# A change to a kernel

A Trainium2 kernel in raw Bass. Each change is traced through the code before it is run; then its result is given, and at the end why.

## The inputs

The reference program's inputs, by name, type and shape:

~~~text
x: float32 [64, 128, 160]
ctx_2048: float32 [64, 77, 256]
fside_S_0: float32 [128]
L0_xattn_a1_wq: float32 [160, 1280]
L0_xattn_a1_wk: float32 [160, 1280]
L0_xattn_a1_wv: float32 [160, 1280]
L0_xattn_a1_wo: float32 [1280, 160]
L0_xattn_a1_bo: float32 [160]
L0_xattn_a2_wq: float32 [160, 1280]
L0_xattn_a2_wk: float32 [256, 1280]
L0_xattn_a2_wv: float32 [256, 1280]
L0_xattn_a2_wo: float32 [1280, 160]
L0_xattn_a2_bo: float32 [160]
L0_xattn_ff_w1: float32 [160, 1280]
L0_xattn_ff_b1: float32 [1280]
L0_xattn_ff_w2: float32 [640, 160]
L0_xattn_ff_b2: float32 [160]
L0_xattn_ln1_g: float32 [160]
L0_xattn_ln1_b: float32 [160]
L0_xattn_ln2_g: float32 [160]
L0_xattn_ln2_b: float32 [160]
L0_xattn_ln3_g: float32 [160]
L0_xattn_ln3_b: float32 [160]
L1_xattn_W_q: float32 [160, 160]
L1_xattn_W_k: float32 [256, 160]
L1_xattn_W_v: float32 [256, 160]
L1_xattn_W_k_ip: float32 [256, 160]
L1_xattn_W_v_ip: float32 [256, 160]
L1_xattn_W_out: float32 [160, 160]
L1_xattn_b_out: float32 [160]
~~~

## The kernel

This version passes the check below. Parts that the changes do not touch are left out, as marked.

~~~python
import concourse.bass as bass
from concourse import mybir
from contextlib import ExitStack
def xattn_program(nc: bass.Bass, D, out: bass.AP):
    fp32 = mybir.dt.float32
    f32r = mybir.dt.float32r
    ALU = mybir.AluOpType
    ACT = mybir.ActivationFunctionType
    AX = mybir.AxisListType.X
    x_dram, ctx_dram = D["x"], D["ctx_2048"]
    B, N, C = x_dram.shape
    T, E = ctx_dram.shape[1:]
    H, DH = 20, 64
    INNER = H * DH
    FF = 4 * C
    GB = 4
    GROUPS = B // GB
    NP = H // 2
    HB = GB // 2
    HT = HB * 128
    U0 = NP * 2
    M = C - 128
    NIP = 4
    TT = T - NIP
    TS = T + NIP + 1
    D1 = C // H
    GS = TT + NIP + 1
# ... lines 28 to 30 left out
    SCALE0, SCALE1 = DH ** -0.5, D1 ** -0.5
    SEM_SCALE, EPS_LN, EPS_L2 = 0.5, 1e-5, 1e-12
    K0 = [N, T]
    NL0 = 2 * U0
# ... lines 35 to 41 left out
    Q1_SLOT = [62, 73]
    PREP_SLOT = [23, 30]
# ... lines 44 to 50 stand in the diff
    FIRST_L0_SLOT = list(range(STEP - NL0, STEP))
    FIRST_NORM_SLOT = {(0, 0): 8, (0, 1): 22, (1, 0): 33, (1, 1): 43, (2, 0): 53}
    VIP_SLOT = 58
    K1_SLOT = (53, 58)
    PT_LAG, PV_LAG, OUT_LAG = 1, 2, 3
# ... lines 56 to 61 left out
    ctx = ExitStack()
    with ctx:
        def sb(name, shape, dt=fp32):
            return ctx.enter_context(nc.sbuf_tensor(name, shape, dt))
# ... lines 66 to 88 left out
        bias = sb("bias", [128, 4, C])
# ... lines 90 to 92 left out
        is_ip = sb("is_ip", [TS, 1])
        not_ip = sb("not_ip", [TS, 1])
# ... lines 95 to 101 left out
        cin, gl = shared[0:TS, :, :], shared[:, :, :]
        cT = sb("cT", [128, 2, 2, GB * TS], f32r)
        cipT = sb("cipT", [128, 2, GB * NIP])
        cst = sb("cst", [TS, 4, HB])
        nx = sb("nx", [128, HB, 256])
        nT = sb("nT", [128, 3, 3, HT], f32r)
        st6 = sb("st6", [128, HB, 6])
# ... lines 109 to 117 stand in the diff
        mx = sb("mx", [128, 2, 4])
        sums = sb("sums", [128, 2, 4])
# ... lines 120 to 126 left out
        q1_hi = sb("q1_hi", [128, 2, HT], f32r)
        q1_lo = sb("q1_lo", [128, 2, HT], f32r)
        q1st_full = sb("q1st", [128, 2 * W1 * HT], f32r)
        q1st = q1st_full[0:96, :].rearrange("p (h w n) -> p h w n", h=2, w=W1)
        k1_hi = sb("k1_hi", [128, 2, GB, T], f32r)
        k1_lo = sb("k1_lo", [128, 2, GB, T], f32r)
        k1st = sb("k1st", [96, W1, GB, T], f32r)
        kbd = sb("kbd", [96, 3, 4, T], f32r)
        vbd_sb = sb("vbd_sb", [H * NIP, 2, H, D1])
        gv = sb("gv", [TT, 2, NP, GV])
        sip = sb("sip", [128, 2, H, NIP])
# ... lines 138 to 143 left out
        o1T = sb("o1T", [128, 256])
        own16 = r20[:, 0, 0:16]
# ... lines 146 to 152 stand in the diff
            return ctx.enter_context(nc.semaphore(name))
        wo_in = sem("wo_in")
        plain_in = sem("plain_in")
        setup_pool = sem("setup_pool")
        early_in = sem("early_in")
        x_first = sem("x_first")
        ln_in = sem("ln_in")
# ... lines 160 to 166 stand in the diff
                 vc_slice[:, :, :, :, :].rearrange("p i c h n -> p (i c h n)")[:, 0:INNER]]
        def rest_of(w):
            return [(w[128:C, :], M * r, M * r + M) for r in range(4)]
        def own_parts(name, tiles, raw, rem_raw):
            w = D[name]
            return [([(w[0:128, :], 0, 128)], tiles[0][:, :], tiles[1][:, :], raw, []),
                    (rest_of(w), tiles[2][:, :], None, rem_raw, [])]
        def context_part(name, tile, raw):
            return ([(D[name].rearrange("(c k) n -> k c n", k=128), 0, 128)], tile[:, :, 0, :], tile[:, :, 1, :],
                    raw.rearrange("p (c n) -> p c n", c=2), [])
        def copied_to(j):
            return q_split[1, :, :, j, :].rearrange("p k n -> k p n"), terms[j].rearrange("k (p n) -> k p n", n=128)
        SPLITS = (own_parts("L0_xattn_a1_wk", w_k0, SE[:, 0:3, :].rearrange("p a b -> p (a b)")[:, 0:INNER], plain_row[:, 0:INNER])
                  + own_parts("L0_xattn_a1_wv", w_v0, later[:, 0, :], later[:, 1, :]))
# ... lines 181 to 186 stand in the diff
        SPLITS += own_parts("L0_xattn_ff_w1", w_1, later[:, 0, :], later[:, 1, :])
        q_raw = keys_row[:, 0:2 * INNER].rearrange("p (j n) -> p j n", j=2)
# ... lines 189 to 201 left out
        for k, w in enumerate(("L0_xattn_a1_bo", "L0_xattn_a2_bo", "L0_xattn_ff_b2", "L1_xattn_b_out")):
            EARLY.append((bias[:, k, :], D[w].partition_broadcast(128)))
        EARLY.append((b_1[:, :], D["L0_xattn_ff_b1"].rearrange("(t p) -> p t", p=128)))
        EARLY.append((fside[:, :], D["fside_S_0"].rearrange("(p a) -> p a", a=1)))
        with nc.Block() as block:
            @block.sync
            def _(sp):
# ... lines 209 to 213 left out
                sp.dma_start(q_raw[:, 0, :], w[0:128, :]).then_inc(raw_in["q"], 16)
                for src, p0, p1 in rest_of(w):
                    sp.dma_start(q_raw[p0:p1, 1, :], src).then_inc(raw_in["q"], 16)
            @block.scalar
            def _(act):
                for dst, src in EARLY[0:2]:
                    act.dma_start(dst, src, allow_slow_non_contiguous=True).then_inc(ln_in, 16)
# ... lines 221 to 227 stand in the diff
                steps = [0]
                def done(ins):
                    steps[0] += 1
                    ins.then_inc(setup_pool, 1)
                    pool.wait_ge(setup_pool, steps[0])
# ... lines 233 to 235 left out
                done(g.memset(cin[:, :, :], 0.0))
                done(g.memset(ident[:, :], 0.0))
                done(g.affine_select(out=ident[:, :], in_=ident[:, :], compare_op=ALU.not_equal, fill=1.0,
                                     base=0, pattern=[[-1, 128]], channel_multiplier=1))
                done(g.memset(is_ip[:, :], 1.0))
                done(g.affine_select(out=is_ip[:, :], in_=is_ip[:, :], compare_op=ALU.is_ge, fill=0.0,
                                     base=-T, pattern=[[0, 1]], channel_multiplier=1))
                done(g.tensor_scalar(not_ip[:, :], is_ip[:, :], -1.0, 1.0, ALU.mult, ALU.add))
                done(g.memset(own16, 1.0))
                done(g.affine_select(out=own16, in_=own16, compare_op=ALU.is_ge, fill=0.0,
                                     base=0, pattern=[[-D1, 16]], channel_multiplier=1))
                done(g.affine_select(out=own16, in_=own16, compare_op=ALU.is_ge, fill=0.0,
                                     base=D1 - 1, pattern=[[D1, 16]], channel_multiplier=-1))
                done(g.tensor_tensor(head_of_row[:, :], own16[:, 0:4], own16[:, 4:8], ALU.add))
                done(g.tensor_tensor(head_of_row[:, :], head_of_row[:, :], own16[:, 8:12], ALU.add))
                done(g.tensor_tensor(head_of_row[:, :], head_of_row[:, :], own16[:, 12:16], ALU.add))
                done(g.memset(own_head, 1.0))
                done(g.affine_select(out=own_head, in_=own_head, compare_op=ALU.is_ge, fill=0.0,
                                     base=0, pattern=[[-NIP, H], [0, D1]], channel_multiplier=1))
                done(g.affine_select(out=own_head, in_=own_head, compare_op=ALU.is_ge, fill=0.0,
                                     base=NIP - 1, pattern=[[NIP, H], [0, D1]], channel_multiplier=-1))
                pk = pick[:, :, :].rearrange("p b (h n) -> p b h n", n=NIP)
# ... lines 258 to 264 stand in the diff
                 "qk_done", "kc_done", "kc_dve", "v_done",
                 "s_done", "mx_done", "sip_in", "exp_done", "sum_done", "p_done", "pt_done", "pts_done", "pv_done", "rs_done", "rr_done",
# ... lines 267 to 275 left out
        names += ["split_high", "split_done"]
        S = {n: sem(n) for n in names}
        SLICED = [("q", lambda name: name[0] == "qk"),
                  ("kc", lambda name: name[0] == "kc"),
                  ("vc", lambda name: name[0] == "v" and 2 * name[2] >= U0)]
        def l1_slots(g):
            return L1_SLOT if g < GROUPS - 1 else LAST_L1_SLOT
        UNIT_AT = {}
# ... lines 284 to 400 left out
        UNITS = [UNIT_AT[t] for t in sorted(UNIT_AT)]
        def l1_count(g, k):
            return GB * W1 * g + k + 1
        def pv_read(place):
            layer, g, n = UNITS[place]
            return (S["ots_done"], NL0 * g + n + 1) if layer == "l0" else (S["on_done"], l1_count(g, n))
        with nc.Block() as block:
            def wait_gv_used(engine, g, b):
                g0, b0 = divmod(GB * g + b - 2, GB)
                if g0 >= 0:
                    engine.wait_ge(S["pv_done"], PLACE[("l1", g0, W1 * b0 + W1 - 1)] + 1)
            @block.sync
            def _(sp):
# ... lines 414 to 424 left out
                def load_x(g, h):
                    g0, h0 = divmod(2 * g + h - 3, 2)
                    if g0 >= 0:
                        sp.wait_ge(S["down_added"], NTH[("down", g0, h0)])
# ... lines 429 to 449 left out
                def load_split(i):
                    if i >= 10:
                        sp.wait_ge(S["kc_made"], NP)
                    elif i == 5:
                        sp.wait_ge(S["q_made"], NP)
                    else:
                        sp.wait_ge(S["split_done"], 2)
                    for src, p0, p1 in SPLITS[i][0]:
                        sp.dma_start(SPLITS[i][3][p0:p1], src).then_inc(split_in[i], 16)
                def load_raw(kind):
                    sp.wait_ge(S["split_done"], 4 if kind == "kc" else 10)
                    w = D["L0_xattn_a2_wk" if kind == "kc" else "L0_xattn_a2_wv"]
                    for c, raw in enumerate(kc_raw if kind == "kc" else vc_raw):
                        sp.dma_start(raw, w[128 * c:128 * c + 128, :]).then_inc(raw_in[kind], 16)
# ... lines 464 to 466 left out
                for t in range(FIRST, LAST):
# ... lines 468 to 472 left out
                    for i in splits_at(t - 1):
                        if SPLITS[i][4]:
                            sp.wait_ge(S["split_done"], i + 1)
# ... lines 476 to 487 left out
                    if t == PLAIN_SLOT:
                        sp.wait_ge(S["vc_made"], NP // 2)
                        for dst, src in PLAIN[2:]:
                            sp.dma_start(dst, src, allow_slow_non_contiguous=True).then_inc(plain_in, 16)
                    for kind, g, h, w in stacks_at(t):
                        r, row = (0, 32 * w) if w < 4 else (1, 96)
                        if kind == "q1":
                            sp.wait_ge(S["q1_done"], 2 * g + h + 1)
                            if g > 0:
                                sp.wait_ge(S["s_done"], PLACE[("l1", g - 1, W1 * (HB * h + HB) - 1)] + 1)
# ... lines 498 to 517 left out
            def _(pe):
                mm = nc.tensor.matmul
# ... lines 520 to 559 left out
                def job(name):
# ... lines 561 to 564 left out
                    if name == AFTER_SPLITS:
                        pe.wait_ge(S["split_done"], len(SPLITS))
# ... lines 567 to 579 left out
                    elif kind == "qk":
# ... lines 581 to 583 left out
                        if (g, i) == (0, 0):
                            pe.wait_ge(S["split_done"], 2)
# ... lines 586 to 595 left out
                    elif kind == "v":
# ... lines 597 to 599 left out
                        elif (g, i) == (0, 0):
                            pe.wait_ge(S["split_done"], 4)
# ... lines 602 to 653 left out
                    elif kind == "y":
                        pe.wait_ge(S["o1T_done"], GB * g + i + 1)
                        mm(ps[:, 0:C], o1T[:, 0:128], w_out[:, :], start=True, stop=False)
                        last = mm(ps[:, 0:C], o1T[:, 128:256], w_rest[:, :], start=False, stop=True)
                    last.then_inc(S["job_full"], 1)
                def wo(g, n):
                    m, p = NL0 * g + n, n % NP
                    if m == 0:
                        pe.wait_ge(wo_in, 16)
                    if m == U0:
# ... lines 664 to 667 left out
                    for b in range(HB):
                        last = mm(PW[:, C * b:C * b + C], OTs[:, n % 2, 128 * b:128 * b + 128], w_o[n // U0][:, p, :],
                                  start=(p == 0 and b == 0), stop=(p == NP - 1), skip_group_check=True)
# ... lines 671 to 699 stand in the diff
                    place, (layer, g, n) = PLACE[u], u
                    if layer == "l0":
                        pe.wait_ge(S["p_done"], NL0 * g + n + 1)
                    else:
                        pe.wait_ge(S["exp_done"], place + 1)
                    if place >= 1:
                        pe.wait_ge(S["pts_done"], place)
                    J = K0[n // U0] if layer == "l0" else TT
                    for i in range(4):
                        last = tr(PT[0:J, 128 * i:128 * i + 128], SE[:, place % 4, J * i:J * i + J], ident[:, :])
                    last.then_inc(S["pt_done"], 1)
                def probs_v(u):
                    place, (layer, g, n) = PLACE[u], u
# ... lines 713 to 716 left out
                    if layer == "l0":
                        pe.wait_ge(S["v_done"], (NL0 * g + n) // 2 + 1)
# ... lines 719 to 727 stand in the diff
                            pe.wait_ge(S["gv_done"], NTH[("ctx1", g, b)])
                            pe.wait_ge(S["gram_done"], NTH[("ctx1", g, b)])
                        for i in range(4):
                            off = D1 * (i % 2)
                            last = mm(PV[:, GV * i + off:GV * i + off + GS + D1],
                                      PTs[0:TT, place % 3, 128 * i:128 * i + 128],
                                      gv[:, b % 2, 2 * w + i // 2, off:off + GS + D1], start=True, stop=True)
                    last.then_inc(S["pv_done"], 1)
# ... lines 736 to 755 stand in the diff
                        if name[0] != "v":
                            job(name)
            @block.scalar
            def _(act):
                a_ = nc.scalar.activation
# ... lines 761 to 763 left out
                def job(name):
                    kind, g, i = name[0], name[1], name[-1]
                    if kind == "cT":
                        w = HB * TS
                        a_(cT[:, :, 0, w * i:w * i + w], take(name)[:, 0:2 * w].rearrange("p (c n) -> p c n", c=2),
                           ACT.Copy).then_inc(S["cT_act"], 1)
                    elif kind == "xT":
                        a_(nT[:, nT_of(name[2], i), 0:2, :].rearrange("p r n -> p (r n)"), take(name)[:, :], ACT.Copy)\
# ... lines 772 to 790 stand in the diff
                        if (g, i) == (0, 0):
                            act.wait_ge(early_in, 16 * (len(EARLY) - 2))
                        if NTH[name] > 2:
                            act.wait_ge(S["h_done"], NTH[name] - 2)
                        a_(gl[:, NTH[name] % 2, :], ps[:, 0:HT], ACT.Gelu, bias=b_1[:, F + t:F + t + 1])\
                            .then_inc(S["gelu_done"], 1)
                    elif kind == "q1":
# ... lines 798 to 801 left out
                        a_(q1_hi[:, :, :].rearrange("p r n -> p (r n)"), ps[:, :], ACT.Copy, scale=SCALE1)\
                            .then_inc(S["q1_hi"], 1)
                    elif kind == "k1":
# ... lines 805 to 809 left out
                        a_(k1_hi[:, r, :, TT:T], ps[:, GB * TS:GB * TS + GB * NIP].rearrange("p (b t) -> p b t", t=NIP),
                           ACT.Copy).then_inc(S["k1_hi"], 1)
# ... lines 812 to 818 left out
                    elif kind == "ipT":
                        a_(ipTs[:, :], take(name)[0:H * NIP, 0:128], ACT.Copy).then_inc(S["ipT_done"], 1)
                    elif kind == "oT1":
                        a_(o1T[:, :], take(name)[:, 0:256], ACT.Copy).then_inc(S["o1T_done"], 1)
                def ot_out(u):
# ... lines 824 to 828 left out
                    a_(OTs[:, n % 2, :], PVS[place % len(PVS)][:, 0:HT], ACT.Copy).then_inc(S["ots_done"], 1)
                def pt_out(u):
                    place, (layer, g, n) = PLACE[u], u
# ... lines 832 to 834 left out
                    J = K0[n // U0] if layer == "l0" else TT
                    a_(PTs[0:J, place % 3, :], PT[0:J, :], ACT.Copy).then_inc(S["pts_done"], 1)
                def exp(u):
                    place, (layer, g, n) = PLACE[u], u
                    act.wait_ge(S["mx_done"], place + 1)
                    if place >= 4:
                        act.wait_ge(S["pt_done"], place - 3)
# ... lines 842 to 853 stand in the diff
                    if g + h:
                        act.wait_ge(S["c_dve"], HB * (2 * g + h))
                    for b in range(HB):
                        if g + h + b:
                            act.wait_ge(S["c_sq"], HB * (2 * g + h) + b)
                        a_(csq, cin[:, b, :], ACT.Square, accum_out=cst[:, 0, b:b + 1]).then_inc(S["c_sq"], 1)
# ... lines 860 to 866 stand in the diff
                    if kind == "vc" and i == 0:
                        act.wait_ge(copied, 16 * 3)
                    if i >= n:
                        act.wait_ge(S["job_full"], JOB[NAME_OF[(kind, i - n)]] + 1)
                        if made_in_slot(kind, i % n, i - 1):
# ... lines 872 to 878 stand in the diff
                            last = a_(tile[:, c, 0, :], whole[:, c0:c0 + w], ACT.Copy)
                        last.then_inc(S[f"{kind}_high"], 1)
                for t in range(FIRST, LAST):
                    for u in outputs_at(t):
                        if u[0] == "l0":
                            ot_out(u)
                    if t in UNIT_AT:
                        exp(UNIT_AT[t])
                    for name in qk_at(t):
                        job(name)
                    if t - PT_LAG in UNIT_AT:
                        pt_out(UNIT_AT[t - PT_LAG])
                    for g, b, part in tails_at(t):
                        if part == 3:
                            act.wait_ge(S["sip_done"], GB * g + b + 1)
                            e = sip[:, b % 2, :, :]
                            a_(e, e, ACT.Exp).then_inc(S["sipe_done"], 1)
# ... lines 896 to 904 left out
            def _(dve):
# ... lines 906 to 966 left out
                def job(name):
                    kind, g, i = name[0], name[1], name[-1]
                    if kind == "cT":
                        ps = take(name)
                        dve.wait_ge(S["cT_act"], 2 * g + i + 1)
                        w = HB * TS
                        ps = ps[:, 0:2 * w].rearrange("p (c n) -> p c n", c=2)
                        v.tensor_tensor(cT[:, :, 1, w * i:w * i + w], ps, cT[:, :, 0, w * i:w * i + w].bitcast(fp32),
                                        ALU.subtract)
                        for c in range(2):
                            last = v.tensor_copy(cipT[:, c, HB * NIP * i:HB * NIP * (i + 1)].rearrange("p (b n) -> p b n", n=NIP),
                                                 ps[:, c, :].rearrange("p (b t) -> p b t", t=TS)[:, :, TT:T])
                        last.then_inc(S["cT_dve"], 1)
                    elif kind == "xT":
                        ps, n = take(name), nT_of(name[2], i)
                        dve.wait_ge(S["nT_act"], NORM[name[1:]] + 1)
                        v.tensor_tensor(nT[:, n, 2, :], ps[:, 0:HT], nT[:, n, 0, :].bitcast(fp32), ALU.subtract)
                        v.tensor_tensor(nT[64:128, n, 1, :], ps[64:128, HT:2 * HT], nT[64:128, n, 1, :].bitcast(fp32),
                                        ALU.subtract).then_inc(S["nT_dve"], 1)
# ... lines 986 to 998 stand in the diff
                                      ps[0:J, :].rearrange("p (b h d) -> p b h d", b=HB, h=4)).then_inc(S["v_done"], 1)
                    elif kind == "ff":
# ... lines 1001 to 1003 left out
                        v.scalar_tensor_tensor(hT[:, t, :], ps[:, HT:2 * HT], b_1[:, t:t + 1],
                                               gl[:, NTH[name] % 2, :], ALU.add, ALU.mult).then_inc(S["h_done"], 1)
# ... lines 1006 to 1012 left out
                    elif kind == "k1":
# ... lines 1014 to 1017 left out
                        v.tensor_tensor(k1_lo[:, r, :, TT:T],
                                        ps[:, GB * TS:GB * TS + GB * NIP].rearrange("p (b t) -> p b t", t=NIP),
                                        k1_hi[:, r, :, TT:T].bitcast(fp32), ALU.subtract).then_inc(S["k1_done"], 1)
                    elif kind == "q1":
                        ps = take(name)
                        dve.wait_ge(S["q1_hi"], 2 * g + i + 1)
                        v.scalar_tensor_tensor(q1_lo[:, :, :].rearrange("p r n -> p (r n)"), ps[:, :], SCALE1,
                                               q1_hi[:, :, :].rearrange("p r n -> p (r n)").bitcast(fp32),
                                               ALU.mult, ALU.subtract).then_inc(S["q1_done"], 1)
                    elif kind == "vip":
                        v.tensor_copy(vip_sb[:, :], take(name)[0:GB * NIP, 0:C]).then_inc(S["vip_done"], 1)
                    elif kind == "ctx1":
# ... lines 1030 to 1032 left out
                        for h in range(2):
                            v.tensor_copy(gv[:, i % 2, :, (D1 + GS) * h:(D1 + GS) * h + D1],
                                          ps[0:TT, TS:TS + C].rearrange("p (q h d) -> p q h d", h=2, d=D1)[:, :, h, :])
                        v.tensor_tensor(vbd_sb[:, i % 2, :, :],
                                        ps[0:H * NIP, TS + C:TS + 2 * C].rearrange("p (h d) -> p h d", d=D1),
                                        own_head, ALU.mult).then_inc(S["gv_done"], 1)
# ... lines 1039 to 1045 left out
                def block_out(g, n):
                    dve.wait_ge(S["wo_done"], NL0 * g + n + 1)
                    dve.wait_ge(S["bias_added"], NORM[(g, n // U0, n // NP % 2)] + 1)
                    x = x_of(g, n // NP % 2)
                    v.tensor_tensor(x, PW[:, 0:HB * C].rearrange("p (b c) -> p b c", c=C), x, ALU.add)\
                        .then_inc(S["x_done"], 1)
# ... lines 1052 to 1061 stand in the diff
                        v.tensor_copy(sip[:, b % 2, 4 * w:4 * w + 4, :], sc[:, :, TT:T]).then_inc(S["sip_in"], 1)
                def prob_sums(u):
                    place, (layer, g, n) = PLACE[u], u
                    m, J = NL0 * g + n, K0[n // U0]
                    dve.wait_ge(S["exp_done"], place + 1)
                    v.tensor_reduce(sums[:, n % 2, :], SE[:, place % 4, 0:4 * J].rearrange("p (i j) -> p i j", j=J), AX, ALU.add)\
# ... lines 1068 to 1072 left out
                def unit_out(u):
                    place, (layer, g, n) = PLACE[u], u
                    PV, j = PVS[place % len(PVS)], l1_count(g, n)
# ... lines 1076 to 1079 left out
                    v.reciprocal(r.unsqueeze(2), o[:, :, D1 + T:D1 + T + 1]).then_inc(S["rr_done"], 1)
# ... lines 1081 to 1086 left out
                    v.tensor_tensor(sem4[:, b % 2, 4 * w:4 * w + 4, :], o[:, :, D1 + TT:D1 + T],
                                    r.unsqueeze(2).to_broadcast([128, 4, NIP]), ALU.mult)
                    gp = SE[:, place % 4, 0:4 * TT].rearrange("p (i j) -> p i j", j=TT)
                    v.tensor_tensor(gp, o[:, :, D1:D1 + TT], gp, ALU.mult).then_inc(S["on_done"], 1)
                    dve.wait_ge(S["on_done"], j)
                    v.tensor_reduce(qq[:, b % 2, 4 * w:4 * w + 4], gp, AX, ALU.add).then_inc(S["qq_done"], 1)
                def image_scores(g, b, part):
                    k, e, j = b % 2, sip[:, b % 2, :, :], GB * g + b
                    if part == 0:
                        dve.wait_ge(S["n20_done"], W1 * (j + 1))
                        then(v.tensor_tensor(r20[:, 1, :], n20[:, k, :], rr[:, k, :], ALU.mult))
                        then(v.tensor_scalar(r20[:, 2, :], r20[:, 1, :], EPS_L2, None, ALU.max))
                        v.reciprocal(r20[:, 3, :], r20[:, 2, :]).then_inc(S["tail_part"], 1)
                    elif part == 1:
                        dve.wait_ge(S["tail_part"], 4 * j + 1)
                        then(v.scalar_tensor_tensor(sem4[:, k, :, :], sem4[:, k, :, :], SEM_SCALE,
                                                    r20[:, 3, :].unsqueeze(2).to_broadcast([128, H, NIP]), ALU.mult, ALU.mult))
                        v.tensor_tensor(e, e, sem4[:, k, :, :], ALU.add)\
                            .then_inc(S["tail_part"], 1)
                    else:
                        dve.wait_ge(S["tail_part"], 4 * j + 2)
                        v.tensor_reduce(r20[:, 1, :], e, AX, ALU.max).then_inc(S["tail_part"], 1)
                        dve.wait_ge(S["tail_part"], 4 * j + 3)
                        v.tensor_tensor(e, e, r20[:, 1, :].unsqueeze(2).to_broadcast([128, H, NIP]), ALU.subtract)\
                            .then_inc(S["sip_done"], 1)
# ... lines 1112 to 1123 stand in the diff
                    dve.wait_ge(S[f"{kind}_high"], made_up_to(kind, i))
# ... lines 1125 to 1135 stand in the diff
                            last = v.tensor_tensor(tile[:, c, 1, :], whole[:, c0:c0 + w], tile[:, c, 0, :].bitcast(fp32),
                                                   ALU.subtract)
                    last.then_inc(S[f"{kind}_made"], 1)
                def image_probs(g, b, part):
                    e, j = sip[:, b % 2, :, :], GB * g + b
                    if part == 3:
                        dve.wait_ge(S["sipe_done"], j + 1)
                        then(v.tensor_reduce(r20[:, 2, :], e, AX, ALU.add))
                        v.reciprocal(r20[:, 3, :], r20[:, 2, :]).then_inc(S["tail_part"], 1)
                    else:
                        dve.wait_ge(S["tail_part"], 4 * j + 4)
                        then(v.tensor_scalar(r20[:, 2, :], r20[:, 3, :], fside[:, 0:1], None, ALU.mult))
                        v.tensor_tensor(e, e, r20[:, 2, :].unsqueeze(2).to_broadcast([128, H, NIP]), ALU.mult)\
                            .then_inc(S["mask_done"], 1)
                for t in range(FIRST, LAST):
                    if l0_at(t) is not None:
                        prob_sums(UNIT_AT[t])
# ... lines 1153 to 1185 left out
            def _(pool):
                gp = nc.gpsimd
# ... lines 1188 to 1192 left out
                def rstd_of(g, k, h):
                    pool.wait_ge(S["ln_stats"], REAL_NORM[(g, k, h)] + 1)
                    then(gp.tensor_scalar(vp[:, :].unsqueeze(2), mv[:, :, 1:2], EPS_LN, None, ALU.add))
                    gp.tensor_tensor(rstd[:, :], vp[:, :], p_mhalf[:, 0:HB], ALU.pow).then_inc(S["rstd_done"], 1)
# ... lines 1197 to 1207 left out
                def norms_of(g, k):
                    b, w = k // W1, k % W1
                    pool.wait_ge(S["qq_done"], l1_count(g, k))
                    if w == 0 and GB * g + b >= 2:
                        pool.wait_ge(S["tail_part"], 4 * (GB * g + b - 2) + 1)
                    gp.tensor_tensor(n20[:, b % 2, 4 * w:4 * w + 4], qq[:, b % 2, 4 * w:4 * w + 4], p_half[:, 0:4], ALU.pow)\
                        .then_inc(S["n20_done"], 1)
                def normalise(u):
                    place, (layer, g, n) = PLACE[u], u
                    J = K0[n // U0]
                    pool.wait_ge(S["rs_done"], NL0 * g + n + 1)
                    e = SE[:, place % 4, 0:4 * J].rearrange("p (i j) -> p i j", j=J)
                    gp.tensor_tensor(e, e, rs[:, n % 2, :].unsqueeze(2).to_broadcast([128, 4, J]), ALU.mult)\
                        .then_inc(S["p_done"], 1)
                def own_keys(g, k):
                    b, w, j = k // W1, k % W1, l1_count(g, k)
                    if b == 0:
                        pool.wait_ge(S[f"k1_in{w}"], 16 * 3 * (g + 1))
                    if j > 3:
                        pool.wait_ge(S["s_done"], PLACE[("l1",) + divmod(j - 4, GB * W1)] + 1)
                    gp.tensor_tensor(kbd[:, j % 3, :, :], k1st[:, w, b, :].unsqueeze(1).to_broadcast([96, 4, T]),
# ... lines 1229 to 1237 stand in the diff
                        normalise(UNIT_AT[t])
                    for g, k, h in norms_at(t - 1):
# ... lines 1240 to 1245 left out
                    for g, h in preps_at(t):
                        pool.wait_ge(S["c_sq"], HB * (2 * g + h + 1))
                        gp.tensor_tensor(cst[:, 1, :], cst[:, 0, :], p_half[0:TS, 0:HB], ALU.pow).then_inc(S["c_pow"], 1)
                    if t - OUT_LAG in UNIT_AT and l0_at(t - OUT_LAG) is None:
                        norms_of(*UNIT_AT[t - OUT_LAG][1:])
# ... lines 1251 to 1272 left out
~~~

## The check

Each version is built for the chip and then run in the instruction-level simulator with its race detector on. The run must end, and the outputs must be finite and agree with the reference within bounds. A version can fail by a data race, a semaphore race, a deadlock, NaN or inf, wrong values, a read of memory that it has not written, or a refusal by the build. The simulator fills memory that was never written with NaN and refuses most reads of bytes that still belong to an earlier tile.

## Change 1, to the kernel above

~~~diff
--- before.py
+++ after.py
@@ -44,7 +44,6 @@
     SPLIT_SLOT = [8, 16, 17, 18, 28, 30, 31, 31, 32, 32, 49, 50]
     SPLIT_LOAD = [None, None, None, None, 21, 28, 21, 21, 21, 21, 47, 47]
     RAW_LOAD = {"kc": 22, "vc": 34}
-    KEYS_ZERO = 32
     LEAD = {"q": 2, "kc": 1, "vc": 1}
     PLAIN_SLOT = 48
     EARLY_SLOT = 10
@@ -109,9 +108,9 @@
         mv = sb("mv", [128, HB, 2])
         rstd = sb("rstd", [128, HB])
         vp = sb("vp", [128, HB])
-        qk = sb("qk", [128, 2, 3, HT])
+        qk = sb("qk", [128, 2, 2, HT])
         v_sb = sb("v_sb", [128, 2, HB, 4, DH])
-        kx = [sb("kx0", [128, 2, 2, HB * T]), sb("kx1", [128, NP, 2, HB * T])]
+        kx = [sb("kx0", [128, 2, HB * T]), sb("kx1", [128, NP, 2, HB * T])]
         SE = sb("SE", [128, 4, 512])
         PTs = sb("PTs", [128, 3, 512])
         OTs = sb("OTs", [128, 2, HT])
@@ -146,7 +145,7 @@
         csq = nx[0:TS, 0, :]
         PG = [ctx.enter_context(nc.psum_tensor(f"PG{i}", [128, 512], fp32)) for i in range(2)]
         PW = ctx.enter_context(nc.psum_tensor("PW", [128, 512], fp32))
-        PS = [ctx.enter_context(nc.psum_tensor(f"PS{i}", [128, 512], fp32)) for i in range(2)]
+        PS = ctx.enter_context(nc.psum_tensor("PS", [128, 2, 512], fp32))
         PT = ctx.enter_context(nc.psum_tensor("PT", [128, 512], fp32))
         PVS = [ctx.enter_context(nc.psum_tensor(f"PV{i}", [128, 512], fp32)) for i in range(2)]
         def sem(name):
@@ -160,7 +159,6 @@
         raw_in = {k: sem(f"raw_{k}") for k in ("q", "kc", "vc")}
         split_in = [sem(f"split_in{i}") for i in range(12)]
         copied = sem("copied")
-        keys_zero = sem("keys_zero")
         plain_row = plain[:, :, :].rearrange("p k n -> p (k n)")
         keys_row = kx[1][:, :, :, :].rearrange("p a e n -> p (a e n)")
         terms = [q1st_full[:, 0:INNER], q1st_full[:, INNER:2 * INNER],
@@ -181,6 +179,7 @@
         for (parts, hi, lo, raw, _), ways in zip(own_parts("L0_xattn_a2_wq", terms, later[:, 2, :], keys_row[:, 0:INNER]),
                                                  ([copied_to(0), copied_to(1)], [copied_to(2)])):
             SPLITS.append((parts, hi, lo, raw, ways))
+        SPLIT_SCALE = {4: SCALE0, 5: SCALE0}
         SPLITS += own_parts("L1_xattn_W_q", w_q1, plain_row[:, 0:C], plain_row[:, C:2 * C])
         SPLITS.append(context_part("L1_xattn_W_k", w_k1, plain_row[:, 2 * C:4 * C]))
         SPLITS.append(context_part("L1_xattn_W_v", w_v1, plain_row[:, 4 * C:6 * C]))
@@ -221,7 +220,6 @@
             @block.vector
             def _(dve):
                 nc.vector.memset(gv[:, :, :, :], 1.0)
-                nc.vector.memset(qk[:, :, :, :], 0.0)
             @block.gpsimd
             def _(pool):
                 g = nc.gpsimd
@@ -258,7 +256,6 @@
                 done(g.memset(pick[:, :, :], 0.0))
                 done(g.affine_select(out=pk, in_=pk, compare_op=ALU.not_equal, fill=1.0, base=0,
                                      pattern=[[-NIP, GB], [0, H], [-1, NIP]], channel_multiplier=1))
-                done(g.memset(kx[0][:, :, :, :], 0.0))
         names = ["x_in0", "x_in1", "x_in2", "c_in", "out_done0", "out_done1", "job_full",
                  "ln_stats", "ln_t", "rstd_done", "nx_done", "nT_act", "nT_dve", "bias_added",
                  "c_sq", "c_pow", "c_dve", "cT_act", "cT_dve",
@@ -671,29 +668,28 @@
                     last.then_inc(S["wo_done"], 1)
                 def scores(u):
                     place, (layer, g, n) = PLACE[u], u
-                    if place >= 2:
-                        pe.wait_ge(S["exp_done"], place - 1)
-                        layer0, g0, n0 = UNITS[place - 2]
-                        if layer0 == "l1":
-                            pe.wait_ge(S["sip_in"], l1_count(g0, n0))
-                    ps = PS[place % 2]
+                    if place >= 1:
+                        pe.wait_ge(S["exp_done"], place)
                     if layer == "l0":
                         J, h, p = K0[n // U0], n // NP % 2, n % NP
                         pe.wait_ge(S["qk_done"], NL0 * g + n + 1)
-                        keys = qk[:, n % 2, 1:3, :]
+                        keys = qk[:, n % 2, 1, :]
                         if n >= U0:
                             pe.wait_ge(S["kc_dve" if h else "kc_done"], NP * g + p + 1)
-                            keys = kx[0][:, p % 2, :, :] if h == 0 else kx[1][:, p, :, :]
+                            keys = kx[0][:, p % 2, :] if h == 0 else kx[1][:, p, 0, :]
                         for b in range(HB):
-                            last = mm(ps[:, 2 * J * b:2 * J * b + 2 * J], qk[:, n % 2, 0, 128 * b:128 * b + 128],
-                                      keys[:, :, J * b:J * b + J], start=True, stop=True)
+                            for e in range(2):
+                                rows = slice(DH * e, DH * e + DH)
+                                last = mm(PS[:, e, J * b:J * b + J],
+                                          qk[rows, n % 2, 0, 128 * b:128 * b + 128],
+                                          keys[rows, J * b:J * b + J], start=True, stop=True)
                     else:
                         b, w = n // W1, n % W1
                         h = b // HB
                         if b % HB == 0:
                             pe.wait_ge(S[f"q1_in{h}{w}"], 16 * 3 * (g + 1))
                         pe.wait_ge(S["kbd_done"], l1_count(g, n))
-                        last = mm(ps[:, 0:4 * T], q1st[:, h, w, 128 * (b % HB):128 * (b % HB) + 128],
+                        last = mm(PS[:, 0, 0:4 * T], q1st[:, h, w, 128 * (b % HB):128 * (b % HB) + 128],
                                   kbd[:, l1_count(g, n) % 3, :, :].rearrange("p h t -> p (h t)"), start=True, stop=True)
                     last.then_inc(S["s_done"], 1)
                 def probs_transposed(u):
@@ -719,9 +715,10 @@
                         J = K0[n // U0]
                         for i in range(4):
                             b, e = divmod(i, 2)
+                            at = 128 * (2 * e + b)
                             last = mm(PV[DH * e:DH * e + DH, 128 * b:128 * b + 128],
                                       v_sb[0:J, n // 2 % 2, b, 2 * (n % 2) + e, :],
-                                      PTs[0:J, place % 3, 128 * i:128 * i + 128], start=True, stop=True)
+                                      PTs[0:J, place % 3, at:at + 128], start=True, stop=True)
                     else:
                         b, w = n // W1, n % W1
                         if w == 0:
@@ -736,20 +733,20 @@
                 for t in range(FIRST, LAST):
                     if t == KEEP_BUSY:
                         keep_busy(20)
-                    if t + 1 in UNIT_AT:
-                        scores(UNIT_AT[t + 1])
                     for name in qk_at(t):
                         job(name)
-                    if t - PT_LAG in UNIT_AT:
-                        probs_transposed(UNIT_AT[t - PT_LAG])
                     for name in late_at(t):
                         if name[0] == "v":
                             job(name)
                     for u in outputs_at(t):
                         if u[0] == "l0":
                             wo(*u[1:])
+                    if t - PT_LAG in UNIT_AT:
+                        probs_transposed(UNIT_AT[t - PT_LAG])
                     for u in products_at(t):
                         probs_v(u)
+                    if t + 1 in UNIT_AT:
+                        scores(UNIT_AT[t + 1])
                     for name in late_at(t):
                         if name[0] == "ipT" and name[1] == GROUPS - 1:
                             keep_busy(14)
@@ -772,19 +769,14 @@
                             .then_inc(S["nT_act"], 1)
                     elif kind == "qk":
                         ps = take(name)
-                        last = a_(qk[:, i % 2, 0, :], ps[:, 0:HT], ACT.Copy, scale=SCALE0)
-                        if i < U0:
-                            for e in range(2):
-                                last = a_(qk[DH * e:DH * e + DH, i % 2, 1 + e, :], ps[DH * e:DH * e + DH, HT:2 * HT],
-                                          ACT.Copy)
-                        last.then_inc(S["qk_done"], 1)
+                        w = 2 if i < U0 else 1
+                        a_(qk[:, i % 2, 0:w, :].rearrange("p a n -> p (a n)"), ps[:, 0:w * HT], ACT.Copy)\
+                            .then_inc(S["qk_done"], 1)
                     elif kind == "kc":
                         ps = take(name)
-                        for e in range(2):
-                            rows = slice(DH * e, DH * e + DH)
-                            last = a_(kx[0][rows, i % 2, e, :].rearrange("p (b t) -> p b t", t=T),
-                                      ps[rows, 0:HB * TS].rearrange("p (b t) -> p b t", t=TS)[:, :, 0:T], ACT.Copy)
-                        last.then_inc(S["kc_done"], 1)
+                        a_(kx[0][:, i % 2, :].rearrange("p (b t) -> p b t", t=T),
+                           ps[:, 0:HB * TS].rearrange("p (b t) -> p b t", t=TS)[:, :, 0:T], ACT.Copy)\
+                            .then_inc(S["kc_done"], 1)
                     elif kind == "ff":
                         h, t = i // F, i % F
                         ps = take(name)
@@ -842,12 +834,12 @@
                         layer0, g0, n0 = UNITS[place - 4]
                         if layer0 == "l1":
                             act.wait_ge(S["qq_done"], l1_count(g0, n0))
-                    J, step = (K0[n // U0],) * 2 if layer == "l0" else (TT, T)
+                    J = K0[n // U0] if layer == "l0" else TT
                     if layer == "l1":
                         act.wait_ge(S["sip_in"], l1_count(g, n))
                     for i in range(4):
-                        last = a_(SE[:, place % 4, J * i:J * i + J], PS[place % 2][:, step * i:step * i + J], ACT.Exp,
-                                  bias=mx[:, place % 2, i:i + 1])
+                        scored = PS[:, i // 2, J * (i % 2):J * (i % 2) + J] if layer == "l0" else PS[:, 0, T * i:T * i + J]
+                        last = a_(SE[:, place % 4, J * i:J * i + J], scored, ACT.Exp, bias=mx[:, place % 2, i:i + 1])
                     last.then_inc(S["exp_done"], 1)
                 def context_squares(g, h):
                     act.wait_ge(S["c_in"], 32 * (2 * g + h + 1))
@@ -860,7 +852,7 @@
                 def split_high(i):
                     parts, hi, lo, raw, _ = SPLITS[i]
                     act.wait_ge(split_in[i], 16 * len(parts))
-                    a_(hi, raw, ACT.Copy).then_inc(S["split_high"], 1)
+                    a_(hi, raw, ACT.Copy, scale=SPLIT_SCALE.get(i, 1.0)).then_inc(S["split_high"], 1)
                 def slice_high(kind, i):
                     n, name, tile = RING[kind], NAME_OF[(kind, i)], slice_tile(kind, i)
                     act.wait_ge(raw_in[kind], 16 * (5 if kind == "q" else 2))
@@ -872,7 +864,8 @@
                             act.wait_ge(S[f"{kind}_stored{i % n}"], 16 * made_in_slot(kind, i % n, i - 1))
                     if kind == "q":
                         p = name[2] % NP
-                        a_(tile[:, 0:3:2, :], q_raw[:, :, 128 * p:128 * p + 128], ACT.Copy).then_inc(S["q_high"], 1)
+                        a_(tile[:, 0:3:2, :], q_raw[:, :, 128 * p:128 * p + 128], ACT.Copy, scale=SCALE0)\
+                            .then_inc(S["q_high"], 1)
                     else:
                         c0, w = (128 * name[2], 128) if kind == "kc" else (256 * (name[2] % (NP // 2)), 256)
                         for c, whole in enumerate(kc_raw if kind == "kc" else vc_raw):
@@ -986,13 +979,11 @@
                     elif kind == "kc":
                         ps = take(name)
                         if (g, i) == (0, 0):
-                            dve.wait_ge(keys_zero, 1)
+                            dve.wait_ge(S["split_done"], 6)
                         dve.wait_ge(S["kc_done"], NP * g + i + 1)
-                        for e in range(2):
-                            rows = slice(DH * e, DH * e + DH)
-                            last = v.tensor_copy(kx[1][rows, i, e, :].rearrange("p (b t) -> p b t", t=T),
-                                                 ps[rows, HB * TS:2 * HB * TS].rearrange("p (b t) -> p b t", t=TS)[:, :, 0:T])
-                        last.then_inc(S["kc_dve"], 1)
+                        v.tensor_copy(kx[1][:, i, 0, :].rearrange("p (b t) -> p b t", t=T),
+                                      ps[:, HB * TS:2 * HB * TS].rearrange("p (b t) -> p b t", t=TS)[:, :, 0:T])\
+                            .then_inc(S["kc_dve"], 1)
                     elif kind == "v":
                         ps, J = take(name), K0[2 * i // U0]
                         v.tensor_copy(v_sb[0:J, i % 2, :, :, :],
@@ -1052,10 +1043,14 @@
                 def softmax_in(u):
                     place, (layer, g, n) = PLACE[u], u
                     dve.wait_ge(S["s_done"], place + 1)
-                    J, step = (K0[n // U0],) * 2 if layer == "l0" else (TT, T)
-                    sc = PS[place % 2][:, 0:4 * step].rearrange("p (i j) -> p i j", j=step)
-                    v.tensor_reduce(mx[:, place % 2, :], sc[:, :, 0:J], AX, ALU.max, negate=True).then_inc(S["mx_done"], 1)
-                    if layer == "l1":
+                    if layer == "l0":
+                        J = K0[n // U0]
+                        sc = PS[:, :, 0:2 * J].rearrange("p e (b j) -> p e b j", j=J)
+                        v.tensor_reduce(mx[:, place % 2, :].rearrange("p (e b) -> p e b", b=2), sc, AX, ALU.max, negate=True)\
+                            .then_inc(S["mx_done"], 1)
+                    else:
+                        sc = PS[:, 0, 0:4 * T].rearrange("p (i j) -> p i j", j=T)
+                        v.tensor_reduce(mx[:, place % 2, :], sc[:, :, 0:TT], AX, ALU.max, negate=True).then_inc(S["mx_done"], 1)
                         b, w = n // W1, n % W1
                         if w == 0 and GB * g + b >= 2:
                             dve.wait_ge(S["job_full"], JOB[("ipT",) + divmod(GB * g + b - 2, GB)] + 1)
@@ -1112,12 +1107,15 @@
                 def split_low(i):
                     parts, hi, lo, raw, _ = SPLITS[i]
                     dve.wait_ge(S["split_high"], i + 1)
+                    scale = SPLIT_SCALE.get(i, 1.0)
                     if lo is not None:
-                        v.tensor_tensor(lo, raw, hi.bitcast(fp32), ALU.subtract).then_inc(S["split_done"], 1)
+                        v.scalar_tensor_tensor(lo, raw, scale, hi.bitcast(fp32), ALU.mult, ALU.subtract)\
+                            .then_inc(S["split_done"], 1)
                     else:
                         for r in (1, 3):
                             rows = slice(M * r, M * r + M)
-                            last = v.tensor_tensor(hi[rows], raw[rows], hi[rows].bitcast(fp32), ALU.subtract)
+                            last = v.scalar_tensor_tensor(hi[rows], raw[rows], scale, hi[rows].bitcast(fp32),
+                                                          ALU.mult, ALU.subtract)
                         last.then_inc(S["split_done"], 1)
                 def slice_low(kind, i):
                     name, tile = NAME_OF[(kind, i)], slice_tile(kind, i)
@@ -1125,11 +1123,12 @@
                     if kind == "q":
                         p = name[2] % NP
                         cols = slice(128 * p, 128 * p + 128)
-                        v.tensor_tensor(tile[:, 1, :], q_raw[:, 0, cols], tile[:, 0, :].bitcast(fp32), ALU.subtract)
+                        v.scalar_tensor_tensor(tile[:, 1, :], q_raw[:, 0, cols], SCALE0, tile[:, 0, :].bitcast(fp32),
+                                               ALU.mult, ALU.subtract)
                         for r in (1, 3):
                             rows = slice(M * r, M * r + M)
-                            last = v.tensor_tensor(tile[rows, 2, :], q_raw[rows, 1, cols], tile[rows, 2, :].bitcast(fp32),
-                                                   ALU.subtract)
+                            last = v.scalar_tensor_tensor(tile[rows, 2, :], q_raw[rows, 1, cols], SCALE0,
+                                                          tile[rows, 2, :].bitcast(fp32), ALU.mult, ALU.subtract)
                     else:
                         c0, w = (128 * name[2], 128) if kind == "kc" else (256 * (name[2] % (NP // 2)), 256)
                         for c, whole in enumerate(kc_raw if kind == "kc" else vc_raw):
@@ -1229,9 +1228,6 @@
                                      head_of_row[0:96, :].unsqueeze(2).to_broadcast([96, 4, T]), ALU.mult)\
                         .then_inc(S["kbd_done"], 1)
                 for t in range(FIRST, LAST):
-                    if t == KEYS_ZERO:
-                        pool.wait_ge(S["split_done"], 6)
-                        gp.memset(kx[1][:, :, :, :], 0.0).then_inc(keys_zero, 1)
                     if t + 2 in UNIT_AT and l0_at(t + 2) is None:
                         own_keys(*UNIT_AT[t + 2][1:])
                     if l0_at(t) is not None:
~~~

### Trace

1. Hunks in order.
 - `KEYS_ZERO` goes.
 - `qk` shrinks from 3 to 2 planes, and `kx0` loses its e axis. `kx1` keeps its shape.
 - `PS` becomes one [128, 2, 512] PSUM tensor.
 - The semaphore `keys_zero` goes.
 - `SPLIT_SCALE = {4: SCALE0, 5: SCALE0}` is new.
 - The memsets of `qk` and `kx[0]` go.
 - `scores` waits on `exp_done >= place`, drops its `sip_in` wait, and issues four K=64 matmuls per layer-0 unit.
 - `probs_v` reads PTs at `128 * (2 * e + b)`.
 - The PE slot order changes: transposes move after v jobs and `wo`, and scores after `probs_v`.
 - The ACT jobs qk and kc, `exp`, `split_high` and `slice_high` change.
 - The DVE kc job, `softmax_in`, `split_low` and `slice_low` change.
 - The Pool memset of `kx[1]` goes.

2. Score arithmetic. Does dropping the zero padding change the product? Before, 128 rows met keys with the other head's half zeroed. Now `rows = slice(DH * e, DH * e + DH)` contracts 64 rows, 0..63 or 64..127, on both operands. The result for head e and image b is the same sum. Both operands start at partition 0 or 64, matching row tiles.

3. PSUM banks. One fp32 plane of 512 is 2 KiB, so e=0 writes bank A and e=1 bank B. Issue order is (b0,e0), (b0,e1), (b1,e0), (b1,e1). Do different row tiles meet in one bank × quadrant? Row tile 0 only touches A, row tile 64 only B. The PSUM page of the Trainium skill forbids different row tiles in one bank at once, and the `e` index of `PS` avoids it. With J=128 the columns end at 256. For layer 1, `PS[:, 0, 0:4 * T]` fits as before. Each matmul is its own group with `start=True`, and a later start clears bits, not data.

4. Completion. `last` is (b1,e1) and carries `s_done`. The TensorE page says matmuls start and end in program order even when tiled, so the increment covers all four.

5. Reuse of the single PS pair. Place 0 has no wait. Place 1 waits `exp_done >= 1`, a middle place 30 waits 30, and the last waits its own index. Readers of unit place-1 are DVE's reduce, DVE's `sip_in` copy and ACT's exp. Exp waits `mx_done`, and for l1 `act.wait_ge(S["sip_in"], l1_count(g, n))`. So `exp_done` implies every reader is finished, and the removed `sip_in` wait is covered. Within one unit ACT and DVE also never read the same bank together, through those two waits.

6. Index order. The reduce views `PS[:, :, 0:2 * J]` as (e b j) and writes mx as (e b), so entry i = 2e+b. Exp takes `PS[:, i // 2, J * (i % 2)...]`: i=0 (e0,b0), 1 (e0,b1), 2 (e1,b0), 3 (e1,b1), with bias i. Sums and normalisation work by i. Transposes place block i at 128·i. In `probs_v`, i=1 gives b=0, e=1, at=256, which is block 2 = (e1,b0). i=2 gives b=1, e=0, at=128, block 1. All match, and the v_sb index and output rows are unchanged. The reduce reads two banks in one instruction, which the advanced-details page allows on TRN2.

7. Scaling. SPLITS order: a1_wk 0,1; a1_wv 2,3; a2_wq 4,5; W_q 6,7; W_k 8; W_v 9; ff_w1 10,11. Keys 4 and 5 are therefore exactly a2_wq. The high part is Copy with scale, and the low is raw·scale − high. In the remainder, rows r=1,3 become the low term from the already scaled high. `slice_high` covers planes 0 and 2 of a q tile, and `slice_low` covers plane 1 and rows 1,3 of plane 2. The DRAM copies take `terms`, already scaled. Then the qk job copies without scale, so q is scaled once and k (from `w_k0`) not at all. SCALE0 = 64^-0.5 = 0.125 is a power of two, so the rounding of the split is unaffected. `scalar_tensor_tensor` has both SBUF inputs at the same start rows, as the subtraction had.

8. Unwritten memory. With memsets gone, who writes qk plane 1? For i < U0, `0:w` with w=2 writes both planes on all 128 rows; for n >= U0 the keys come from kx. `kx[0][:, i % 2, :]` is written for both b and all T on 128 rows, and `kx[1][:, i, 0, :]` likewise. Plane e=1 of kx1 is never read as keys. It remains only in `keys_row` staging.

9. WAR on `kx[1]`. keys_row holds q_raw, then the raw of split 5. The load of split 5 waits `q_made >= NP`. DVE now waits `split_done >= 6` before the first write, and that count follows split 5's high and low. Can DVE wait for itself? Formerly it waited `keys_zero`, which Pool raised only after the same `split_done >= 6`, so the dependency was already there and a DVE order with kc before split 5 would have hung already.

10. The qk slot WAR. ACT overwrites `qk[i % 2]` with no printed wait on `s_done`. The PE qk job now precedes scores(t+1). Does it overwrite that unit's operands? In the old order scores(t+1) came before `qk_at(t)`, so these jobs serve t+2 or later. For t+2 the slot is that of the unit two before, at t or earlier, and ACT reaches the job after `exp(UNIT_AT[t])`, which needs that unit's scores. A lead of three would race, and the definition of `qk_at` is left out.

11. PE order and cycles. At slot t the scores of t+1 wait for exp(t), whose scores were issued in slot t-1. ACT issues `ot_out`, then exp(t), before qk and `pt_out`. `wo` waits `ots_done` from that `ot_out`, whose product was issued in slot t-1. `probs_transposed(t-1)` waits on exp or normalise of t-1. `probs_v(t-2)` waits `pts_done` from ACT slot t-1. No cycle on these lines.

12. Two tighter waits remain. Exp of an l1 unit at t needs `sip_in`, and DVE's copy with w=0 needs the ipT job of image j-2. PE must issue that job by slot t-1, since late jobs of slot t now follow the wait on exp(t). Two images back is at least five l1 units, so whether the room is enough depends on where `late_at` places ipT. The v jobs before scores need a PG bank freed by an earlier consumer, and DVE's slot order is left out. Neither shows a cycle in print.

13. Setup. `done` counts steps itself, so removing its last memset moves no other count. The Block ends before the main one. Space only shrinks, and PSUM stays at 2+1+2+1+2 = 8 banks.

14. Weighing. No printed line gives a certain fault. Riskiest is the reuse of the single `PS` pair with row-tiled writes, closed by `pe.wait_ge(S["exp_done"], place)` and by one bank per row tile. Residual risk is the qk lead and a slot-order cycle in left-out schedules. The forecast is that the version will pass.

Verdict before the run: it passes the check (chance of passing: 77 in 100).

### Result

The version passed the check. It also gave the right result on a Trainium2 chip.

## Why change 1 passed

A near version failed with a data race:

~~~text
PsumBankConflict: PSUM bank conflict (core 0): PE WRITE(PS) and the earlier DVE READ(PS) both use PSUM bank 3, partitions 0-31, and nothing orders them: the earlier instruction is DVE instruction #29 and engine PE is only synchronized with DVE instructions through #22.
Prior Instruction I-54538 : DVE TensorReduce wait:S[s_done]>=1 out=[dt.float32@mx_set:[[8, 128], [1, 4]]] in=[dt.float32@PS_set:[[1024, 128], [512, 2], [128, 2], [1, 128]]] op=AluOpType.max axis=AxisListType.X negate=True  update:S[mx_done]++1
[cut]
~~~

From that version to this one (the hunks that bear on the fault; 4 others are left out):

~~~diff
--- before.py
+++ after.py
@@ -669,10 +669,6 @@
                 def scores(u):
                     place, (layer, g, n) = PLACE[u], u
-                    if place >= 2:
-                        pe.wait_ge(S["exp_done"], place - 1)
-                        layer0, g0, n0 = UNITS[place - 2]
-                        if layer0 == "l1":
-                            pe.wait_ge(S["sip_in"], l1_count(g0, n0))
-                    half = HT * (place % 2)
+                    if place >= 1:
+                        pe.wait_ge(S["exp_done"], place)
                     if layer == "l0":
                         J, h, p = K0[n // U0], n // NP % 2, n % NP
@@ -685,5 +681,5 @@
                             for e in range(2):
                                 rows = slice(DH * e, DH * e + DH)
-                                last = mm(PS[:, e, half + J * b:half + J * b + J],
+                                last = mm(PS[:, e, J * b:J * b + J],
                                           qk[rows, n % 2, 0, 128 * b:128 * b + 128],
                                           keys[rows, J * b:J * b + J], start=True, stop=True)
@@ -1051,15 +1044,16 @@
                     place, (layer, g, n) = PLACE[u], u
                     dve.wait_ge(S["s_done"], place + 1)
-                    J, step = (K0[n // U0],) * 2 if layer == "l0" else (TT, T)
-                    half = HT * (place % 2)
-                    sc = PS[:, :, half:half + 2 * step].rearrange("p e (b j) -> p e b j", j=step)
-                    v.tensor_reduce(mx[:, place % 2, :].rearrange("p (e b) -> p e b", b=2), sc[:, :, :, 0:J], AX, ALU.max,
-                                    negate=True).then_inc(S["mx_done"], 1)
-                    if layer == "l1":
+                    if layer == "l0":
+                        J = K0[n // U0]
+                        sc = PS[:, :, 0:2 * J].rearrange("p e (b j) -> p e b j", j=J)
+                        v.tensor_reduce(mx[:, place % 2, :].rearrange("p (e b) -> p e b", b=2), sc, AX, ALU.max, negate=True)\
+                            .then_inc(S["mx_done"], 1)
+                    else:
+                        sc = PS[:, 0, 0:4 * T].rearrange("p (i j) -> p i j", j=T)
+                        v.tensor_reduce(mx[:, place % 2, :], sc[:, :, 0:TT], AX, ALU.max, negate=True).then_inc(S["mx_done"], 1)
                         b, w = n // W1, n % W1
                         if w == 0 and GB * g + b >= 2:
                             dve.wait_ge(S["job_full"], JOB[("ipT",) + divmod(GB * g + b - 2, GB)] + 1)
-                        v.tensor_copy(sip[:, b % 2, 4 * w:4 * w + 4, :].rearrange("p (e b) n -> p e b n", b=2),
-                                      sc[:, :, :, TT:T]).then_inc(S["sip_in"], 1)
+                        v.tensor_copy(sip[:, b % 2, 4 * w:4 * w + 4, :], sc[:, :, TT:T]).then_inc(S["sip_in"], 1)
                 def prob_sums(u):
                     place, (layer, g, n) = PLACE[u], u
~~~

The easiest place to break is the shared score buffer `PS`. Every layer-0 unit writes both of its banks, and DVE and then ACT read them.

The rule is that two engines may not be in one PSUM bank × quadrant at once, whatever the columns. The PSUM page states it, and the message applies it ("both use PSUM bank 3, partitions 0-31").

The near version separated consecutive units only by columns, `half = HT * (place % 2)`, and its scores waited `exp_done` at `place - 1`, and only from `place >= 2`. Place 1 therefore had no such wait. The reduce named waits `s_done>=1`, so it is place 0's. From place 2 on the matmuls wait for `exp_done` of at least 1, and place 0's exp follows its `mx_done`, so the unordered PE write is a matmul of place 1, in the other half of the same bank. PG0, PG1 and PW come before `PS`, which fits bank 3.

Here `if place >= 1: pe.wait_ge(S["exp_done"], place)` holds the matmuls until the previous unit's exp is done. That exp waits for `mx_done`, and in layer 1 also for `sip_in`, so both DVE reads are over too. The kernel before the change was protected by separate tensors, `PS[place % 2]`.

Among TensorE writes, row tile 0 writes plane 0 and row tile 64 writes plane 1, so the two never share a bank within a unit.

The trace in hindsight. The forecast was right. Step 5 decided it: `exp_done >= place` covers the reduce, the `sip_in` copy and the exp of the previous unit. Step 3 adds one bank per row tile. Recounted: PSUM is 2+1+2+1+2 = 8 banks, and the split list has 12 entries with a2_wq at 4 and 5. Steps 10, 11 and 12 leaned on left-out schedules (`qk_at`, `outputs_at`, `late_at`). The passing run settles for the simulator that the qk lead does not race and that the new PE order closes no cycle. The chip result shows right values there.

To carry over. When score buffers of consecutive units are merged into shared PSUM banks, check that the writer waits for every reader of the previous unit in that bank × quadrant.
